# A change to a kernel

A Trainium2 kernel in Tile for eight cores. Each change is traced through the code before it is run; then its result is given, and at the end why.

## The inputs

From the reference program:

~~~python
kernel_name = 'mk_seq_preln_d1_jaxref_r8_22c363'
~~~

The reference program's inputs, by name, type and shape, before any split over the cores:

~~~text
L0_attn_tokens: bfloat16 [32, 256, 128]
L0_attn_norm_w: bfloat16 [128]
L0_attn_Wq: bfloat16 [128, 1024]
L0_attn_Wkv: bfloat16 [128, 2048]
L0_attn_Wo: bfloat16 [1024, 128]
L0_attn_q_gamma: bfloat16 [16, 64]
L0_attn_k_gamma: bfloat16 [16, 64]
L0_ffn_w1: bfloat16 [512, 128]
L0_ffn_b1: bfloat16 [512]
L0_ffn_w2: bfloat16 [128, 512]
L0_ffn_b2: bfloat16 [128]
~~~

## The kernel

This version passes the check below.

~~~python
from concourse import mybir
import concourse.bass as bass
from concourse.masks import make_identity
AF = mybir.ActivationFunctionType
ALU = mybir.AluOpType
AX = mybir.AxisListType
BF = mybir.dt.bfloat16
F16 = mybir.dt.float16
F32 = mybir.dt.float32
I32 = mybir.dt.int32
NB = 4
H = 16
DH = 64
SCL = 64.0 / 50.0
CAP = 50.0 / 8.0
EPS_LN = 1e-5
EPS_RMS = 1.1920929e-07
def input_shard_spec():
    return {"L0_attn_tokens": (("core_a", "core_b", "hbm"), None, None)}
def newton_rsqrt(nc, pool, y, x, shape, iters=2, tag="nr"):
    s = pool.tile(shape, I32, name=tag + "_s")
    t = pool.tile(shape, F32, name=tag + "_t")
    cur = pool.tile(shape, F32, name=tag + "_y")
    nc.vector.tensor_scalar(s[:], x.bitcast(I32), 1, None, op0=ALU.logical_shift_right)
    nc.vector.tensor_scalar(cur[:].bitcast(I32), s[:], -1.0, float(0x5F3759DF), op0=ALU.mult, op1=ALU.add)
    for k in range(iters):
        nc.vector.scalar_tensor_tensor(t[:], x, -0.5, cur[:], op0=ALU.mult, op1=ALU.mult)
        nc.vector.tensor_tensor(t[:], t[:], cur[:], op=ALU.mult)
        dst = y if k == iters - 1 else cur[:]
        nc.vector.scalar_tensor_tensor(dst, t[:], 1.5, cur[:], op0=ALU.add, op1=ALU.mult)
def kernel(tc, ins, outs):
    nc = tc.nc
    tokens = ins["L0_attn_tokens"]
    out = outs[0]
    from contextlib import ExitStack
    with ExitStack() as es:
        cst = es.enter_context(tc.tile_pool(name="cst", bufs=1))
        wk = es.enter_context(tc.tile_pool(name="wk", bufs=2))
        pp = es.enter_context(tc.tile_pool(name="pp", bufs=2))
        ps_s = es.enter_context(tc.tile_pool(name="ps_s", bufs=2, space=bass.MemoryType.PSUM))
        ps_o = es.enter_context(tc.tile_pool(name="ps_o", bufs=1, space=bass.MemoryType.PSUM))
        ps_m = es.enter_context(tc.tile_pool(name="ps_m", bufs=2, space=bass.MemoryType.PSUM))
        x = cst.tile([128, NB, 2, 128], BF, name="x")
        for b in range(NB):
            nc.sync.dma_start(out=x[:, b], in_=tokens[b].rearrange("(p t) d -> p t d", t=2))
        wq = cst.tile([128, 1024], BF, name="wq")
        wkv = cst.tile([128, 2048], BF, name="wkv")
        nc.scalar.dma_start(out=wq[:], in_=ins["L0_attn_Wq"][:, :])
        nc.scalar.dma_start(out=wkv[:], in_=ins["L0_attn_Wkv"][:, :])
        nw = cst.tile([128, 1], BF, name="nw")
        nc.sync.dma_start(out=nw[:], in_=ins["L0_attn_norm_w"][:].rearrange("(p f) -> p f", f=1))
        gall = cst.tile([32, 64], BF, name="gall")
        nc.sync.dma_start(out=gall[0:16, :], in_=ins["L0_attn_q_gamma"][:, :])
        nc.sync.dma_start(out=gall[16:32, :], in_=ins["L0_attn_k_gamma"][:, :])
        wo = cst.tile([128, 8, 128], BF, name="wo")
        nc.sync.dma_start(out=wo[:], in_=ins["L0_attn_Wo"][:, :].rearrange("(c p) d -> p c d", p=128))
        w1 = cst.tile([128, 4, 128], BF, name="w1")
        nc.sync.dma_start(out=w1[:], in_=ins["L0_ffn_w1"][:, :].rearrange("(c p) d -> p c d", p=128))
        w2 = cst.tile([128, 512], BF, name="w2")
        nc.sync.dma_start(out=w2[:], in_=ins["L0_ffn_w2"][:, :])
        b1 = cst.tile([128, 4], BF, name="b1")
        nc.sync.dma_start(out=b1[:], in_=ins["L0_ffn_b1"][:].rearrange("(c p) -> p c", p=128))
        b2 = cst.tile([1, 128], BF, name="b2")
        nc.sync.dma_start(out=b2[:], in_=ins["L0_ffn_b2"][:].rearrange("(f p) -> f p", f=1))
        ident = cst.tile([128, 128], BF, name="ident")
        make_identity(nc, ident[:])
        ones2 = cst.tile([128, 2], BF, name="ones2")
        nc.gpsimd.memset(ones2[:], 0.0)
        nc.gpsimd.memset(ones2[0:64, 0:1], 1.0)
        nc.gpsimd.memset(ones2[64:128, 1:2], 1.0)
        ones1 = cst.tile([1, 128], BF, name="ones1")
        nc.gpsimd.memset(ones1[:], 1.0)
        ncap = cst.tile([128, 1], F32, name="ncap")
        nc.gpsimd.memset(ncap[:], -CAP)
        g1 = cst.tile([32, 64], F32, name="g1")
        nc.gpsimd.tensor_scalar(g1[:], gall[:], 1.0, None, op0=ALU.add)
        sel = cst.tile([32, 32, 64], BF, name="sel")
        nc.gpsimd.tensor_copy(sel[:], g1[:].unsqueeze(1).to_broadcast([32, 32, 64]))
        nc.gpsimd.affine_select(out=sel[:], in_=sel[:], pattern=[[-1, 32], [0, 64]], compare_op=ALU.is_equal,
                                fill=0.0, base=0, channel_multiplier=1)
        st = cst.tile([128, 8, 6], F32, name="st")
        mv = cst.tile([128, 8, 2], F32, name="mv")
        xn = cst.tile([128, 8, 128], BF, name="xn")
        xnT = cst.tile([128, 8, 128], BF, name="xnT")
        rs = cst.tile([128, 8], F32, name="rs")
        vv = cst.tile([128, 8], F32, name="vv")
        for t in range(8):
            nc.vector.bn_stats(st[:, t, :], x[:, t // 2, t % 2, :])
        for t in range(8):
            nc.vector.bn_aggr(mv[:, t, :], st[:, t, :])
        nc.vector.tensor_scalar(vv[:], mv[:, :, 1], 1.0 + EPS_RMS, EPS_RMS * EPS_LN, op0=ALU.mult, op1=ALU.add)
        newton_rsqrt(nc, wk, rs[:], vv[:], [128, 8], iters=3, tag="n8")
        for t in range(8):
            nc.vector.tensor_scalar(xn[:, t], x[:, t // 2, t % 2, :], mv[:, t, 0:1], rs[:, t:t + 1],
                                    op0=ALU.subtract, op1=ALU.mult)
        nwf = cst.tile([128, 1], F32, name="nwf")
        nc.vector.tensor_copy(nwf[:], nw[:])
        for g in range(2):
            pt = ps_m.tile([128, 512], BF, name="mmb", tag="mm")
            for k in range(4):
                nc.tensor.transpose(pt[:, 128 * k:128 * k + 128], xn[:, 4 * g + k], ident[:])
            nc.vector.tensor_scalar(xnT[:, 4 * g:4 * g + 4].rearrange("p a b -> p (a b)"), pt[:], nwf[:, 0:1], None,
                                    op0=ALU.mult)
        sg1 = cst.tile([128, 4, 128], BF, name="sg1")
        nc.scalar.sign(sg1[:], w1[:])
        sg2 = cst.tile([128, 512], BF, name="sg2")
        nc.scalar.sign(sg2[:], w2[:])
        al1 = cst.tile([128, 4], F32, name="al1")
        al2 = cst.tile([128, 1], F32, name="al2")
        nc.vector.tensor_reduce(al1[:], w1[:], op=ALU.add, axis=AX.X, apply_absolute_value=True)
        nc.vector.tensor_reduce(al2[:], w2[:], op=ALU.add, axis=AX.X, apply_absolute_value=True)
        nc.vector.tensor_scalar(al1[:], al1[:], 1.0 / 128.0, None, op0=ALU.mult)
        nc.vector.tensor_scalar(al2[:], al2[:], 1.0 / 512.0, None, op0=ALU.mult)
        bw2 = cst.tile([128, 512], BF, name="bw2")
        nc.vector.tensor_scalar(bw2[:], sg2[:], al2[:, 0:1], None, op0=ALU.mult)
        b1f = cst.tile([128, 4], F32, name="b1f")
        nc.vector.tensor_copy(b1f[:], b1[:])
        w1T = cst.tile([128, 4, 128], BF, name="w1T")
        w2T = cst.tile([128, 4, 128], BF, name="w2T")
        qk = cst.tile([128, NB, 16, 256], BF, name="qk")
        v = cst.tile([128, NB, 2, H, 65], BF, name="v")
        nc.gpsimd.memset(v[:, :, :, :, 64:65], 1.0)
        x1 = cst.tile([128, 8, 128], F32, name="x1")
        x2T = cst.tile([128, 8, 128], BF, name="x2T")
        def project(b):
            rhs = xnT[:, 2 * b:2 * b + 2].rearrange("p a b -> p (a b)")
            raw = wk.tile([128, 16, 256], BF, name="raw")
            sq = wk.tile([128, 16, 256], BF, name="sq")
            for g in range(8):
                pt = ps_m.tile([128, 2, 256], F32, name="mm", tag="mm")
                for k in range(2):
                    c = 2 * g + k
                    w = wq[:, 128 * c:128 * c + 128] if c < 8 else wkv[:, 128 * (c - 8):128 * (c - 8) + 128]
                    nc.tensor.matmul(pt[:, k], w, rhs, start=True, stop=True)
                nc.vector.tensor_copy(raw[:, 2 * g:2 * g + 2], pt[:])
                nc.gpsimd.tensor_tensor(sq[:, 2 * g:2 * g + 2], raw[:, 2 * g:2 * g + 2], raw[:, 2 * g:2 * g + 2], op=ALU.mult)
            ss = ps_m.tile([128, 2, 32], F32, name="mms", tag="mm")
            for t in range(2):
                for c in range(16):
                    nc.tensor.matmul(ss[:, t, 2 * c:2 * c + 2], sq[:, c, 128 * t:128 * t + 128], ones2[:], start=True, stop=True)
            sv = wk.tile([128, 2, 32], F32, name="sv")
            nc.vector.tensor_scalar(sv[:], ss[:], 1e-24, None, op0=ALU.max)
            r = wk.tile([128, 2, 32], BF, name="r")
            newton_rsqrt(nc, wk, r[:], sv[:], [128, 2, 32], iters=2, tag="n64")
            rp = ps_m.tile([32, 2, 128], BF, name="mmr", tag="mm")
            for t in range(2):
                nc.tensor.transpose(rp[:, t], r[:, t], ident[:])
            rT = wk.tile([32, 256], BF, name="rT")
            nc.vector.tensor_copy(rT[:], rp[:].rearrange("p a b -> p (a b)"))
            for g in range(8):
                pt = ps_m.tile([128, 2, 256], F32, name="mm", tag="mm")
                for k in range(2):
                    c = 2 * g + k
                    nc.tensor.matmul(pt[:, k], sel[:, 2 * c:2 * c + 2, :].rearrange("p a b -> p (a b)"), rT[:], start=True, stop=True)
                nc.vector.tensor_tensor(qk[:, b, 2 * g:2 * g + 2], raw[:, 2 * g:2 * g + 2], pt[:], op=ALU.mult)
            for t in range(2):
                for g in range(2):
                    pt = ps_m.tile([128, 8, 64], F32, name="mmv", tag="mm")
                    nc.tensor.matmul(pt[:].rearrange("p a b -> p (a b)"), xnT[:, 2 * b + t], wkv[:, 1024 + 512 * g:1536 + 512 * g],
                                     start=True, stop=True)
                    nc.vector.tensor_copy(v[:, b, t, 8 * g:8 * g + 8, 0:64], pt[:])
        def scores(b, g):
            tt = pp.tile([128, 4, 1024], F16, name="tt")
            pT = pp.tile([128, 4, 2, 2, 256], BF, name="pT")
            for k in range(4):
                c = 4 * g + k
                sp = ps_s.tile([128, 2, 2, 256], F32, name="sp")
                for jt in range(2):
                    for h2 in range(2):
                        lo = 64 * h2
                        nc.tensor.matmul(sp[:, h2, jt], qk[lo:lo + 64, b, 8 + c, 128 * jt:128 * jt + 128],
                                         qk[lo:lo + 64, b, c, :], start=True, stop=True)
                nc.scalar.activation(tt[:, k], sp[:].rearrange("p a b c -> p (a b c)"), AF.Tanh, scale=SCL)
            nc.scalar.activation(pT[:].rearrange("p a b c d -> p (a b c d)"), tt[:].rearrange("p a b -> p (a b)"),
                                 AF.Exp, bias=ncap[:, 0:1], scale=CAP)
            return pT
        oTs = {}
        def values(b, g, pT):
            for it in range(2):
                op = ps_o.tile([128, 2, 512], F32, name="op")
                for k in range(8):
                    dst = op[:, k // 4, 65 * (k % 4):65 * (k % 4) + 65]
                    for jt in range(2):
                        nc.tensor.matmul(dst, pT[:, k // 2, k % 2, jt, 128 * it:128 * it + 128], v[:, b, jt, 8 * g + k, :],
                                         start=(jt == 0), stop=(jt == 1))
                o4 = op[:, :, 0:260].rearrange("p a (h d) -> p a h d", h=4)
                rd = wk.tile([128, 2, 4], F32, name="rd")
                nc.vector.reciprocal(rd[:], o4[:, :, :, 64])
                on = wk.tile([128, 2, 4, 64], BF, name="on")
                nc.vector.tensor_tensor(on[:], o4[:, :, :, 0:64], rd[:].unsqueeze(3).to_broadcast([128, 2, 4, 64]), op=ALU.mult)
                tp = ps_m.tile([128, 4, 128], BF, name="mmt", tag="mm")
                onf = on[:].rearrange("p a h d -> p (a h d)")
                for k in range(4):
                    nc.tensor.transpose(tp[:, k], onf[:, 128 * k:128 * k + 128], ident[:])
                if (b, it) not in oTs:
                    oTs[(b, it)] = wk.tile([128, 8, 128], BF, name=f"oT{it}")
                nc.vector.tensor_copy(oTs[(b, it)][:, 4 * g:4 * g + 4], tp[:])
        def attn_out(b):
            for it in range(2):
                t = 2 * b + it
                oT = oTs[(b, it)]
                ap = ps_m.tile([128, 128], F32, name="mma", tag="mm")
                for c in range(8):
                    nc.tensor.matmul(ap[:], oT[:, c], wo[:, c], start=(c == 0), stop=(c == 7))
                nc.vector.tensor_tensor(x1[:, t], ap[:], x[:, b, it, :], op=ALU.add)
                s6 = wk.tile([128, 6], F32, name="s6")
                nc.vector.bn_stats(s6[:], x1[:, t])
                m2 = wk.tile([128, 2], F32, name="m2")
                nc.vector.bn_aggr(m2[:], s6[:])
                ve = wk.tile([128, 1], F32, name="ve")
                nc.vector.tensor_scalar(ve[:], m2[:, 1:2], EPS_LN, None, op0=ALU.add)
                r2 = wk.tile([128, 1], F32, name="r2")
                newton_rsqrt(nc, wk, r2[:], ve[:], [128, 1], iters=3, tag="n1")
                x2 = wk.tile([128, 128], BF, name="x2")
                nc.vector.tensor_scalar(x2[:], x1[:, t], m2[:, 0:1], r2[:, 0:1], op0=ALU.subtract, op1=ALU.mult)
                tp = ps_m.tile([128, 128], BF, name="mmx", tag="mm")
                nc.tensor.transpose(tp[:], x2[:], ident[:])
                nc.vector.tensor_copy(x2T[:, t], tp[:])
        def ffn(bs):
            n = 256 * len(bs)
            t0 = 2 * bs[0]
            hT = wk.tile([128, 4, 512], BF, name="hT")
            for c in range(4):
                pt = ps_m.tile([128, 512], F32, name="mmh", tag="mm")
                nc.tensor.matmul(pt[:, 0:n], w1T[:, c], x2T[:, t0:t0 + 2 * len(bs)].rearrange("p a b -> p (a b)"), start=True, stop=True)
                nc.scalar.activation(hT[:, c, 0:n], pt[:, 0:n], AF.Gelu, bias=b1f[:, c:c + 1], scale=al1[:, c:c + 1])
            fin = wk.tile([128, 4, 128], BF, name="fin")
            for k in range(2 * len(bs)):
                pt = ps_m.tile([128, 128], F32, name="mmf", tag="mm")
                nc.tensor.matmul(pt[:], ones1[:], b2[:], start=True, stop=False)
                for c in range(4):
                    nc.tensor.matmul(pt[:], hT[:, c, 128 * k:128 * k + 128], w2T[:, c], start=False, stop=(c == 3))
                nc.vector.tensor_tensor(fin[:, k], pt[:], x1[:, t0 + k], op=ALU.add)
            return fin
        project(0)
        for src, dstT in ((sg1, w1T), (bw2, w2T)):
            pt = ps_m.tile([128, 4, 128], BF, name="mmw", tag="mm")
            for k in range(4):
                nc.tensor.transpose(pt[:, k], src[:, k] if src is sg1 else src[:, 128 * k:128 * k + 128], ident[:])
            nc.vector.tensor_copy(dstT[:], pt[:])
        prev = None
        for b in range(NB):
            for g in range(2):
                cur = (b, g, scores(b, g))
                if g == 0 and b + 1 < NB:
                    project(b + 1)
                if prev is not None:
                    values(*prev)
                    if prev[1] == 1:
                        attn_out(prev[0])
                prev = cur
        values(*prev)
        attn_out(prev[0])
        every = cst.tile([128, 2, 8, 512], BF, name="every")
        for half in range(2):
            fin = ffn([2 * half, 2 * half + 1])
            with tc.collective(replica_groups=[list(range(8))], shared_outs=[every[:, half]], sems=1) as cc:
                (recv,) = cc.sems
                inc = cc.remote_dma_broadcast_einops(every[:, half], fin[:].rearrange("p a b -> p (a b)"), remote_sem=recv, repeat="R p f -> S p R f")
                cc.wait_inc(recv, 16, acquire=[every[:, half]])
            for bb in range(2):
                b = 2 * half + bb
                nc.sync.dma_start(out=out.rearrange("(r b) (p t) d -> b p r (t d)", r=8, t=2)[b],
                                  in_=every[:, half, :, 256 * bb:256 * bb + 256])
~~~

## The check

Each version is built for the chip and then run in the instruction-level simulator with its race detector on. The run must end, and the outputs must be finite and agree with the reference within bounds. A version can fail by a data race, a semaphore race, a deadlock, NaN or inf, wrong values, a read of memory that it has not written, or a refusal by the build. The simulator fills memory that was never written with NaN and refuses most reads of bytes that still belong to an earlier tile. Tile gives a tile its slot at its first write; tiles of one tag take their slots in the order in which the code first writes them, while other ready work may be reordered; a deadlock over slots is found when the kernel is built.

## Change 1, to the kernel above

~~~diff
--- before.py
+++ after.py
@@ -1,3 +1,4 @@
+from contextlib import ExitStack
 from concourse import mybir
 import concourse.bass as bass
 from concourse.masks import make_identity
@@ -10,73 +11,89 @@
 I32 = mybir.dt.int32
 NB = 4
 H = 16
-DH = 64
 SCL = 64.0 / 50.0
 CAP = 50.0 / 8.0
 EPS_LN = 1e-5
 EPS_RMS = 1.1920929e-07
+GMIN = 2.0 ** -20
 def input_shard_spec():
     return {"L0_attn_tokens": (("core_a", "core_b", "hbm"), None, None)}
-def newton_rsqrt(nc, pool, y, x, shape, iters=2, tag="nr"):
+def rsqrt_newton(nc, pool, y, x, shape, iters, tag, eng="v"):
     s = pool.tile(shape, I32, name=tag + "_s")
     t = pool.tile(shape, F32, name=tag + "_t")
     cur = pool.tile(shape, F32, name=tag + "_y")
     nc.vector.tensor_scalar(s[:], x.bitcast(I32), 1, None, op0=ALU.logical_shift_right)
     nc.vector.tensor_scalar(cur[:].bitcast(I32), s[:], -1.0, float(0x5F3759DF), op0=ALU.mult, op1=ALU.add)
     for k in range(iters):
-        nc.vector.scalar_tensor_tensor(t[:], x, -0.5, cur[:], op0=ALU.mult, op1=ALU.mult)
-        nc.vector.tensor_tensor(t[:], t[:], cur[:], op=ALU.mult)
         dst = y if k == iters - 1 else cur[:]
-        nc.vector.scalar_tensor_tensor(dst, t[:], 1.5, cur[:], op0=ALU.add, op1=ALU.mult)
+        if eng == "v":
+            nc.vector.scalar_tensor_tensor(t[:], x, -0.5, cur[:], op0=ALU.mult, op1=ALU.mult)
+            nc.vector.tensor_tensor(t[:], t[:], cur[:], op=ALU.mult)
+            nc.vector.scalar_tensor_tensor(dst, t[:], 1.5, cur[:], op0=ALU.add, op1=ALU.mult)
+        else:
+            nc.gpsimd.tensor_tensor(t[:], x, cur[:], op=ALU.mult)
+            nc.gpsimd.tensor_tensor(t[:], t[:], cur[:], op=ALU.mult)
+            nc.gpsimd.tensor_scalar(t[:], t[:], -0.5, 1.5, op0=ALU.mult, op1=ALU.add)
+            nc.gpsimd.tensor_tensor(dst, t[:], cur[:], op=ALU.mult)
 def kernel(tc, ins, outs):
     nc = tc.nc
     tokens = ins["L0_attn_tokens"]
     out = outs[0]
-    from contextlib import ExitStack
     with ExitStack() as es:
         cst = es.enter_context(tc.tile_pool(name="cst", bufs=1))
         wk = es.enter_context(tc.tile_pool(name="wk", bufs=2))
         pp = es.enter_context(tc.tile_pool(name="pp", bufs=2))
+        dr = es.enter_context(tc.tile_pool(name="dr", bufs=2, space=bass.MemoryType.DRAM))
         ps_s = es.enter_context(tc.tile_pool(name="ps_s", bufs=2, space=bass.MemoryType.PSUM))
         ps_o = es.enter_context(tc.tile_pool(name="ps_o", bufs=1, space=bass.MemoryType.PSUM))
         ps_m = es.enter_context(tc.tile_pool(name="ps_m", bufs=2, space=bass.MemoryType.PSUM))
         x = cst.tile([128, NB, 2, 128], BF, name="x")
-        for b in range(NB):
+        wq = cst.tile([128, 1024], BF, name="wq")
+        wk_raw = cst.tile([128, 1024], BF, name="wk_raw")
+        wv = cst.tile([128, 1024], BF, name="wv")
+        gq = cst.tile([128, 1024], BF, name="gq")
+        gk = cst.tile([128, 1024], BF, name="gk")
+        gpart = cst.tile([128, 2, 8], BF, name="gpart")
+        nw = cst.tile([128, 1], BF, name="nw")
+        wo = cst.tile([128, 8, 128], BF, name="wo")
+        w1 = cst.tile([128, 4, 128], BF, name="w1")
+        w2 = cst.tile([128, 512], BF, name="w2")
+        b1 = cst.tile([128, 4], BF, name="b1")
+        b2 = cst.tile([1, 128], BF, name="b2")
+        def flat_bcast(ap):
+            f = ap[:, :].flatten()
+            return f.unsqueeze(0).to_broadcast([128, 1024])
+        nc.sync.dma_start(out=x[:, 0], in_=tokens[0].rearrange("(p t) d -> p t d", t=2))
+        nc.scalar.dma_start(out=wk_raw[:], in_=ins["L0_attn_Wkv"][:, 0:1024])
+        nc.gpsimd.dma_start(out=nw[:], in_=ins["L0_attn_norm_w"][:].rearrange("(p f) -> p f", f=1))
+        nc.sync.dma_start(out=gq[:], in_=flat_bcast(ins["L0_attn_q_gamma"]))
+        nc.gpsimd.dma_start(out=gk[:], in_=flat_bcast(ins["L0_attn_k_gamma"]))
+        nc.scalar.dma_start(out=wq[:], in_=ins["L0_attn_Wq"][:, :])
+        nc.sync.dma_start(out=wv[:], in_=ins["L0_attn_Wkv"][:, 1024:2048])
+        for j, nm in enumerate(("L0_attn_q_gamma", "L0_attn_k_gamma")):
+            nc.gpsimd.dma_start(out=gpart[:, j], in_=ins[nm][:, :].rearrange("(c two) d -> (two d) c", two=2))
+        for b in range(1, NB):
             nc.sync.dma_start(out=x[:, b], in_=tokens[b].rearrange("(p t) d -> p t d", t=2))
-        wq = cst.tile([128, 1024], BF, name="wq")
-        wkv = cst.tile([128, 2048], BF, name="wkv")
-        nc.scalar.dma_start(out=wq[:], in_=ins["L0_attn_Wq"][:, :])
-        nc.scalar.dma_start(out=wkv[:], in_=ins["L0_attn_Wkv"][:, :])
-        nw = cst.tile([128, 1], BF, name="nw")
-        nc.sync.dma_start(out=nw[:], in_=ins["L0_attn_norm_w"][:].rearrange("(p f) -> p f", f=1))
-        gall = cst.tile([32, 64], BF, name="gall")
-        nc.sync.dma_start(out=gall[0:16, :], in_=ins["L0_attn_q_gamma"][:, :])
-        nc.sync.dma_start(out=gall[16:32, :], in_=ins["L0_attn_k_gamma"][:, :])
-        wo = cst.tile([128, 8, 128], BF, name="wo")
+        nc.scalar.dma_start(out=w1[:], in_=ins["L0_ffn_w1"][:, :].rearrange("(c p) d -> p c d", p=128))
+        nc.sync.dma_start(out=w2[:], in_=ins["L0_ffn_w2"][:, :])
         nc.sync.dma_start(out=wo[:], in_=ins["L0_attn_Wo"][:, :].rearrange("(c p) d -> p c d", p=128))
-        w1 = cst.tile([128, 4, 128], BF, name="w1")
-        nc.sync.dma_start(out=w1[:], in_=ins["L0_ffn_w1"][:, :].rearrange("(c p) d -> p c d", p=128))
-        w2 = cst.tile([128, 512], BF, name="w2")
-        nc.sync.dma_start(out=w2[:], in_=ins["L0_ffn_w2"][:, :])
-        b1 = cst.tile([128, 4], BF, name="b1")
-        nc.sync.dma_start(out=b1[:], in_=ins["L0_ffn_b1"][:].rearrange("(c p) -> p c", p=128))
-        b2 = cst.tile([1, 128], BF, name="b2")
-        nc.sync.dma_start(out=b2[:], in_=ins["L0_ffn_b2"][:].rearrange("(f p) -> f p", f=1))
+        nc.gpsimd.dma_start(out=b1[:], in_=ins["L0_ffn_b1"][:].rearrange("(c p) -> p c", p=128))
+        nc.gpsimd.dma_start(out=b2[:], in_=ins["L0_ffn_b2"][:].rearrange("(f p) -> f p", f=1))
         ident = cst.tile([128, 128], BF, name="ident")
         make_identity(nc, ident[:])
-        ones2 = cst.tile([128, 2], BF, name="ones2")
-        nc.gpsimd.memset(ones2[:], 0.0)
-        nc.gpsimd.memset(ones2[0:64, 0:1], 1.0)
-        nc.gpsimd.memset(ones2[64:128, 1:2], 1.0)
+        ncap = cst.tile([128, 1], F32, name="ncap")
+        nc.vector.memset(ncap[:], -CAP)
+        erms = cst.tile([128, 1], F32, name="erms")
+        nc.vector.memset(erms[:], EPS_RMS * EPS_LN)
         ones1 = cst.tile([1, 128], BF, name="ones1")
-        nc.gpsimd.memset(ones1[:], 1.0)
-        ncap = cst.tile([128, 1], F32, name="ncap")
-        nc.gpsimd.memset(ncap[:], -CAP)
-        g1 = cst.tile([32, 64], F32, name="g1")
-        nc.gpsimd.tensor_scalar(g1[:], gall[:], 1.0, None, op0=ALU.add)
-        sel = cst.tile([32, 32, 64], BF, name="sel")
-        nc.gpsimd.tensor_copy(sel[:], g1[:].unsqueeze(1).to_broadcast([32, 32, 64]))
-        nc.gpsimd.affine_select(out=sel[:], in_=sel[:], pattern=[[-1, 32], [0, 64]], compare_op=ALU.is_equal,
+        nc.vector.memset(ones1[:], 1.0)
+        wsum = cst.tile([128, 8, 2, 2], BF, name="wsum")
+        nc.vector.memset(wsum[:], 0.0)
+        nc.vector.memset(wsum[0:64, :, 0, 0:1], 1.0)
+        nc.vector.memset(wsum[64:128, :, 0, 1:2], 1.0)
+        sel = cst.tile([16, 16, 64], BF, name="sel")
+        nc.gpsimd.memset(sel[:], 1.0)
+        nc.gpsimd.affine_select(out=sel[:], in_=sel[:], pattern=[[-1, 16], [0, 64]], compare_op=ALU.is_equal,
                                 fill=0.0, base=0, channel_multiplier=1)
         st = cst.tile([128, 8, 6], F32, name="st")
         mv = cst.tile([128, 8, 2], F32, name="mv")
@@ -84,181 +101,283 @@
         xnT = cst.tile([128, 8, 128], BF, name="xnT")
         rs = cst.tile([128, 8], F32, name="rs")
         vv = cst.tile([128, 8], F32, name="vv")
-        for t in range(8):
-            nc.vector.bn_stats(st[:, t, :], x[:, t // 2, t % 2, :])
-        for t in range(8):
-            nc.vector.bn_aggr(mv[:, t, :], st[:, t, :])
-        nc.vector.tensor_scalar(vv[:], mv[:, :, 1], 1.0 + EPS_RMS, EPS_RMS * EPS_LN, op0=ALU.mult, op1=ALU.add)
-        newton_rsqrt(nc, wk, rs[:], vv[:], [128, 8], iters=3, tag="n8")
-        for t in range(8):
-            nc.vector.tensor_scalar(xn[:, t], x[:, t // 2, t % 2, :], mv[:, t, 0:1], rs[:, t:t + 1],
-                                    op0=ALU.subtract, op1=ALU.mult)
         nwf = cst.tile([128, 1], F32, name="nwf")
-        nc.vector.tensor_copy(nwf[:], nw[:])
-        for g in range(2):
-            pt = ps_m.tile([128, 512], BF, name="mmb", tag="mm")
-            for k in range(4):
-                nc.tensor.transpose(pt[:, 128 * k:128 * k + 128], xn[:, 4 * g + k], ident[:])
-            nc.vector.tensor_scalar(xnT[:, 4 * g:4 * g + 4].rearrange("p a b -> p (a b)"), pt[:], nwf[:, 0:1], None,
-                                    op0=ALU.mult)
-        sg1 = cst.tile([128, 4, 128], BF, name="sg1")
-        nc.scalar.sign(sg1[:], w1[:])
-        sg2 = cst.tile([128, 512], BF, name="sg2")
-        nc.scalar.sign(sg2[:], w2[:])
-        al1 = cst.tile([128, 4], F32, name="al1")
-        al2 = cst.tile([128, 1], F32, name="al2")
-        nc.vector.tensor_reduce(al1[:], w1[:], op=ALU.add, axis=AX.X, apply_absolute_value=True)
-        nc.vector.tensor_reduce(al2[:], w2[:], op=ALU.add, axis=AX.X, apply_absolute_value=True)
-        nc.vector.tensor_scalar(al1[:], al1[:], 1.0 / 128.0, None, op0=ALU.mult)
-        nc.vector.tensor_scalar(al2[:], al2[:], 1.0 / 512.0, None, op0=ALU.mult)
-        bw2 = cst.tile([128, 512], BF, name="bw2")
-        nc.vector.tensor_scalar(bw2[:], sg2[:], al2[:, 0:1], None, op0=ALU.mult)
-        b1f = cst.tile([128, 4], F32, name="b1f")
-        nc.vector.tensor_copy(b1f[:], b1[:])
-        w1T = cst.tile([128, 4, 128], BF, name="w1T")
-        w2T = cst.tile([128, 4, 128], BF, name="w2T")
-        qk = cst.tile([128, NB, 16, 256], BF, name="qk")
-        v = cst.tile([128, NB, 2, H, 65], BF, name="v")
-        nc.gpsimd.memset(v[:, :, :, :, 64:65], 1.0)
+        def norm1(t0, n, fast):
+            for t in range(t0, t0 + n):
+                nc.vector.bn_stats(st[:, t, :], x[:, t // 2, t % 2, :])
+            for t in range(t0, t0 + n):
+                nc.vector.bn_aggr(mv[:, t, :], st[:, t, :])
+            if fast:
+                nc.scalar.activation(vv[:, t0:t0 + n], mv[:, t0:t0 + n, 1], AF.Sqrt, scale=1.0 + EPS_RMS, bias=erms[:, 0:1])
+                nc.vector.reciprocal(rs[:, t0:t0 + n], vv[:, t0:t0 + n])
+            else:
+                nc.vector.tensor_scalar(vv[:, t0:t0 + n], mv[:, t0:t0 + n, 1], 1.0 + EPS_RMS, EPS_RMS * EPS_LN, op0=ALU.mult, op1=ALU.add)
+                rsqrt_newton(nc, wk, rs[:, t0:t0 + n], vv[:, t0:t0 + n], [128, n], 3, "n1", eng="p")
+            for t in range(t0, t0 + n):
+                nc.vector.tensor_scalar(xn[:, t], x[:, t // 2, t % 2, :], mv[:, t, 0:1], rs[:, t:t + 1],
+                                        op0=ALU.subtract, op1=ALU.mult)
+            for t in range(t0, t0 + n, 2):
+                pt = ps_m.tile([128, 256], BF, name="mmb", tag="mm")
+                for k in range(2):
+                    nc.tensor.transpose(pt[:, 128 * k:128 * k + 128], xn[:, t + k], ident[:])
+                nc.vector.tensor_scalar(xnT[:, t:t + 2].rearrange("p a b -> p (a b)"), pt[:], nwf[:, 0:1], None, op0=ALU.mult)
+        g = cst.tile([128, 1024], BF, name="g")
+        wkg = cst.tile([128, 1024], BF, name="wkg")
+        gp = cst.tile([128, 8], F32, name="gp")
+        gz = cst.tile([128, 8], F32, name="gz")
+        def fold_gamma():
+            g1 = cst.tile([128, 1024], F32, name="g1")
+            gz1 = cst.tile([128, 1024], F32, name="gz1")
+            nc.vector.tensor_scalar(gk[:], gk[:], 1.0, None, op0=ALU.add)
+            nc.vector.scalar_tensor_tensor(g1[:], gq[:], 1.0, gk[:], op0=ALU.add, op1=ALU.mult)
+            nc.vector.tensor_scalar(gz1[:], g1[:], 0.0, GMIN, op0=ALU.is_equal, op1=ALU.mult)
+            nc.vector.tensor_tensor(g[:], g1[:], gz1[:], op=ALU.add)
+            nc.vector.tensor_tensor(wkg[:], wk_raw[:], g[:], op=ALU.mult)
+            gkp = cst.tile([128, 8], BF, name="gkp")
+            nc.vector.tensor_scalar(gkp[:], gpart[:, 1], 1.0, None, op0=ALU.add)
+            nc.vector.scalar_tensor_tensor(gp[:], gpart[:, 0], 1.0, gkp[:], op0=ALU.add, op1=ALU.mult)
+            nc.vector.tensor_scalar(gz[:], gp[:], 0.0, GMIN, op0=ALU.is_equal, op1=ALU.mult)
+            gb = cst.tile([128, 8], BF, name="gb")
+            nc.vector.tensor_tensor(gb[:], gp[:], gz[:], op=ALU.add)
+            nc.vector.tensor_tensor(gp[:], gb[:], gb[:], op=ALU.mult)
+            nc.vector.reciprocal(gp[:], gp[:])
+            nc.vector.tensor_copy(wsum[0:64, :, 1, 0], gp[0:64])
+            nc.vector.tensor_copy(wsum[64:128, :, 1, 1], gp[64:128])
+        qks, vs = {}, {}
+        def qk_of(b):
+            if b not in qks:
+                qks[b] = wk.tile([128, 8, 2, 256], BF, name="qk")
+            return qks[b]
+        def v_of(b):
+            if b not in vs:
+                vs[b] = wk.tile([128, 2, H, 65], BF, name="v")
+                nc.gpsimd.memset(vs[b][:, :, :, 64:65], 1.0)
+            return vs[b]
         x1 = cst.tile([128, 8, 128], F32, name="x1")
         x2T = cst.tile([128, 8, 128], BF, name="x2T")
-        def project(b):
+        raws, sqs = {}, {}
+        def w_of(c, j):
+            return (wkg if j else wq)[:, 128 * c:128 * c + 128]
+        def proj_tile(b, c, evac="v", square="p"):
             rhs = xnT[:, 2 * b:2 * b + 2].rearrange("p a b -> p (a b)")
-            raw = wk.tile([128, 16, 256], BF, name="raw")
-            sq = wk.tile([128, 16, 256], BF, name="sq")
-            for g in range(8):
-                pt = ps_m.tile([128, 2, 256], F32, name="mm", tag="mm")
-                for k in range(2):
-                    c = 2 * g + k
-                    w = wq[:, 128 * c:128 * c + 128] if c < 8 else wkv[:, 128 * (c - 8):128 * (c - 8) + 128]
-                    nc.tensor.matmul(pt[:, k], w, rhs, start=True, stop=True)
-                nc.vector.tensor_copy(raw[:, 2 * g:2 * g + 2], pt[:])
-                nc.gpsimd.tensor_tensor(sq[:, 2 * g:2 * g + 2], raw[:, 2 * g:2 * g + 2], raw[:, 2 * g:2 * g + 2], op=ALU.mult)
-            ss = ps_m.tile([128, 2, 32], F32, name="mms", tag="mm")
+            if b not in raws:
+                raws[b] = wk.tile([128, 8, 2, 256], BF, name="raw")
+                sqs[b] = wk.tile([128, 8, 2, 256], BF, name="sq")
+            raw, sq = raws[b], sqs[b]
+            pt = ps_m.tile([128, 2, 256], F32, name="mm", tag="mm")
+            for j in range(2):
+                nc.tensor.matmul(pt[:, j], w_of(c, j), rhs, start=True, stop=True)
+            if evac == "v":
+                nc.vector.tensor_copy(raw[:, c], pt[:])
+            else:
+                nc.scalar.copy(raw[:, c], pt[:])
+            if square == "a":
+                nc.scalar.square(sq[:, c], pt[:])
+            else:
+                nc.gpsimd.tensor_tensor(sq[:, c], raw[:, c], raw[:, c], op=ALU.mult)
+        def head_norm(b, c0, n, fast):
+            sq = sqs[b]
+            ss = ps_m.tile([128, 2, n, 2, 2], F32, name="mms", tag="mm")
             for t in range(2):
-                for c in range(16):
-                    nc.tensor.matmul(ss[:, t, 2 * c:2 * c + 2], sq[:, c, 128 * t:128 * t + 128], ones2[:], start=True, stop=True)
-            sv = wk.tile([128, 2, 32], F32, name="sv")
-            nc.vector.tensor_scalar(sv[:], ss[:], 1e-24, None, op0=ALU.max)
-            r = wk.tile([128, 2, 32], BF, name="r")
-            newton_rsqrt(nc, wk, r[:], sv[:], [128, 2, 32], iters=2, tag="n64")
-            rp = ps_m.tile([32, 2, 128], BF, name="mmr", tag="mm")
+                for c in range(n):
+                    for j in range(2):
+                        nc.tensor.matmul(ss[:, t, c, j], sq[:, c0 + c, j, 128 * t:128 * t + 128], wsum[:, c0 + c, j], start=True, stop=True)
+            ssf = ss[:].rearrange("p a b c d -> p (a b c d)")
+            m = 8 * n
+            sv = wk.tile([128, m], F32, name=f"sv{m}")
+            nc.vector.tensor_scalar(sv[:], ssf, 1e-24, None, op0=ALU.max)
+            r = wk.tile([128, 2, 4 * n], BF, name=f"r{m}")
+            rf = r[:].rearrange("p a b -> p (a b)")
+            if fast:
+                sd = wk.tile([128, m], F32, name=f"sd{m}")
+                nc.scalar.sqrt(sd[:], sv[:])
+                with nc.allow_low_precision(reason="bf16 scale"):
+                    nc.vector.reciprocal(rf, sd[:])
+            else:
+                rsqrt_newton(nc, wk, rf, sv[:], [128, m], 2, f"n{m}")
+            rp = ps_m.tile([4 * n, 2, 128], BF, name=f"mmr{n}", tag="mm")
             for t in range(2):
                 nc.tensor.transpose(rp[:, t], r[:, t], ident[:])
-            rT = wk.tile([32, 256], BF, name="rT")
+            rT = wk.tile([4 * n, 256], BF, name=f"rT{n}")
             nc.vector.tensor_copy(rT[:], rp[:].rearrange("p a b -> p (a b)"))
-            for g in range(8):
+            return rT
+        def scale_psum(b, c0, n, rT):
+            for c in range(n):
                 pt = ps_m.tile([128, 2, 256], F32, name="mm", tag="mm")
-                for k in range(2):
-                    c = 2 * g + k
-                    nc.tensor.matmul(pt[:, k], sel[:, 2 * c:2 * c + 2, :].rearrange("p a b -> p (a b)"), rT[:], start=True, stop=True)
-                nc.vector.tensor_tensor(qk[:, b, 2 * g:2 * g + 2], raw[:, 2 * g:2 * g + 2], pt[:], op=ALU.mult)
-            for t in range(2):
-                for g in range(2):
-                    pt = ps_m.tile([128, 8, 64], F32, name="mmv", tag="mm")
-                    nc.tensor.matmul(pt[:].rearrange("p a b -> p (a b)"), xnT[:, 2 * b + t], wkv[:, 1024 + 512 * g:1536 + 512 * g],
-                                     start=True, stop=True)
-                    nc.vector.tensor_copy(v[:, b, t, 8 * g:8 * g + 8, 0:64], pt[:])
-        def scores(b, g):
-            tt = pp.tile([128, 4, 1024], F16, name="tt")
-            pT = pp.tile([128, 4, 2, 2, 256], BF, name="pT")
+                for j in range(2):
+                    o = 4 * c + 2 * j
+                    nc.tensor.matmul(pt[:, j], sel[:, o:o + 2, :].rearrange("p a b -> p (a b)"), rT[:], start=True, stop=True)
+                nc.vector.tensor_tensor(qk_of(b)[:, c0 + c], raws[b][:, c0 + c], pt[:], op=ALU.mult)
+        def bcast_dma(rT):
+            rd = dr.tile([32, 256], BF, name="rdram")
+            nc.sync.dma_start(out=rd[:], in_=rT[:])
+            R = wk.tile([128, 16, 256], BF, name="R")
+            for h2 in range(2):
+                src = rd[:].rearrange("(c h) t -> h c t", h=2)[h2].unsqueeze(0).to_broadcast([64, 16, 256])
+                nc.sync.dma_start(out=R[64 * h2:64 * h2 + 64], in_=src)
+            return R
+        def scale_sbuf(b, c0, n, R, eng):
+            eng.tensor_tensor(qk_of(b)[:, c0:c0 + n].rearrange("p a b c -> p (a b c)"),
+                              raws[b][:, c0:c0 + n].rearrange("p a b c -> p (a b c)"),
+                              R[:, 2 * c0:2 * c0 + 2 * n].rearrange("p a b -> p (a b)"), op=ALU.mult)
+        def v_tile(b, t, gg, eng="v"):
+            pt = ps_m.tile([128, 8, 64], F32, name="mmv", tag="mm")
+            nc.tensor.matmul(pt[:].rearrange("p a b -> p (a b)"), xnT[:, 2 * b + t], wv[:, 512 * gg:512 * gg + 512],
+                             start=True, stop=True)
+            if eng == "v":
+                nc.vector.tensor_copy(v_of(b)[:, t, 8 * gg:8 * gg + 8, 0:64], pt[:])
+            else:
+                nc.scalar.copy(v_of(b)[:, t, 8 * gg:8 * gg + 8, 0:64], pt[:])
+        tts, pTs = {}, {}
+        def score_tile(b, gg, k):
+            if k == 0:
+                tts[b, gg] = pp.tile([128, 4, 1024], F16, name="tt")
+                pTs[b, gg] = pp.tile([128, 4, 2, 2, 256], BF, name="pT")
+            c = 4 * gg + k
+            sp = ps_s.tile([128, 2, 2, 256], F32, name="sp")
+            for jt in range(2):
+                for h2 in range(2):
+                    lo = 64 * h2
+                    nc.tensor.matmul(sp[:, h2, jt], qk_of(b)[lo:lo + 64, c, 1, 128 * jt:128 * jt + 128],
+                                     qk_of(b)[lo:lo + 64, c, 0, :], start=True, stop=True)
+            nc.scalar.activation(tts[b, gg][:, k], sp[:].rearrange("p a b c -> p (a b c)"), AF.Tanh, scale=SCL)
+        def exp_tile(b, gg):
+            nc.scalar.activation(pTs[b, gg][:].rearrange("p a b c d -> p (a b c d)"),
+                                 tts[b, gg][:].rearrange("p a b -> p (a b)"), AF.Exp, bias=ncap[:, 0:1], scale=CAP)
+        oTs = {}
+        def values(b, gg, it):
+            pT = pTs[b, gg]
+            op = ps_o.tile([128, 2, 512], F32, name="op")
+            for k in range(8):
+                dst = op[:, k // 4, 65 * (k % 4):65 * (k % 4) + 65]
+                for jt in range(2):
+                    nc.tensor.matmul(dst, pT[:, k // 2, k % 2, jt, 128 * it:128 * it + 128], v_of(b)[:, jt, 8 * gg + k, :],
+                                     start=(jt == 0), stop=(jt == 1))
+            o4 = op[:, :, 0:260].rearrange("p a (h d) -> p a h d", h=4)
+            rd = wk.tile([128, 2, 4], F32, name="rd")
+            nc.vector.reciprocal(rd[:], o4[:, :, :, 64])
+            on = wk.tile([128, 2, 4, 64], BF, name="on")
+            nc.vector.tensor_tensor(on[:], o4[:, :, :, 0:64], rd[:].unsqueeze(3).to_broadcast([128, 2, 4, 64]), op=ALU.mult)
+            tp = ps_m.tile([128, 4, 128], BF, name="mmt", tag="mm")
+            onf = on[:].rearrange("p a h d -> p (a h d)")
             for k in range(4):
-                c = 4 * g + k
-                sp = ps_s.tile([128, 2, 2, 256], F32, name="sp")
-                for jt in range(2):
-                    for h2 in range(2):
-                        lo = 64 * h2
-                        nc.tensor.matmul(sp[:, h2, jt], qk[lo:lo + 64, b, 8 + c, 128 * jt:128 * jt + 128],
-                                         qk[lo:lo + 64, b, c, :], start=True, stop=True)
-                nc.scalar.activation(tt[:, k], sp[:].rearrange("p a b c -> p (a b c)"), AF.Tanh, scale=SCL)
-            nc.scalar.activation(pT[:].rearrange("p a b c d -> p (a b c d)"), tt[:].rearrange("p a b -> p (a b)"),
-                                 AF.Exp, bias=ncap[:, 0:1], scale=CAP)
-            return pT
-        oTs = {}
-        def values(b, g, pT):
-            for it in range(2):
-                op = ps_o.tile([128, 2, 512], F32, name="op")
-                for k in range(8):
-                    dst = op[:, k // 4, 65 * (k % 4):65 * (k % 4) + 65]
-                    for jt in range(2):
-                        nc.tensor.matmul(dst, pT[:, k // 2, k % 2, jt, 128 * it:128 * it + 128], v[:, b, jt, 8 * g + k, :],
-                                         start=(jt == 0), stop=(jt == 1))
-                o4 = op[:, :, 0:260].rearrange("p a (h d) -> p a h d", h=4)
-                rd = wk.tile([128, 2, 4], F32, name="rd")
-                nc.vector.reciprocal(rd[:], o4[:, :, :, 64])
-                on = wk.tile([128, 2, 4, 64], BF, name="on")
-                nc.vector.tensor_tensor(on[:], o4[:, :, :, 0:64], rd[:].unsqueeze(3).to_broadcast([128, 2, 4, 64]), op=ALU.mult)
-                tp = ps_m.tile([128, 4, 128], BF, name="mmt", tag="mm")
-                onf = on[:].rearrange("p a h d -> p (a h d)")
-                for k in range(4):
-                    nc.tensor.transpose(tp[:, k], onf[:, 128 * k:128 * k + 128], ident[:])
-                if (b, it) not in oTs:
-                    oTs[(b, it)] = wk.tile([128, 8, 128], BF, name=f"oT{it}")
-                nc.vector.tensor_copy(oTs[(b, it)][:, 4 * g:4 * g + 4], tp[:])
-        def attn_out(b):
+                nc.tensor.transpose(tp[:, k], onf[:, 128 * k:128 * k + 128], ident[:])
+            if (b, it) not in oTs:
+                oTs[(b, it)] = wk.tile([128, 8, 128], BF, name=f"oT{it}")
+            nc.vector.tensor_copy(oTs[(b, it)][:, 4 * gg:4 * gg + 4], tp[:])
+        def attn_out(b, eng):
+            m2 = wk.tile([128, 2, 2], F32, name="m2")
             for it in range(2):
                 t = 2 * b + it
-                oT = oTs[(b, it)]
                 ap = ps_m.tile([128, 128], F32, name="mma", tag="mm")
                 for c in range(8):
-                    nc.tensor.matmul(ap[:], oT[:, c], wo[:, c], start=(c == 0), stop=(c == 7))
+                    nc.tensor.matmul(ap[:], oTs[(b, it)][:, c], wo[:, c], start=(c == 0), stop=(c == 7))
                 nc.vector.tensor_tensor(x1[:, t], ap[:], x[:, b, it, :], op=ALU.add)
                 s6 = wk.tile([128, 6], F32, name="s6")
                 nc.vector.bn_stats(s6[:], x1[:, t])
-                m2 = wk.tile([128, 2], F32, name="m2")
-                nc.vector.bn_aggr(m2[:], s6[:])
-                ve = wk.tile([128, 1], F32, name="ve")
-                nc.vector.tensor_scalar(ve[:], m2[:, 1:2], EPS_LN, None, op0=ALU.add)
-                r2 = wk.tile([128, 1], F32, name="r2")
-                newton_rsqrt(nc, wk, r2[:], ve[:], [128, 1], iters=3, tag="n1")
+                nc.vector.bn_aggr(m2[:, it], s6[:])
+            ve = wk.tile([128, 2], F32, name="ve")
+            nc.vector.tensor_scalar(ve[:], m2[:, :, 1], EPS_LN, None, op0=ALU.add)
+            r2 = wk.tile([128, 2], F32, name="r2")
+            rsqrt_newton(nc, wk, r2[:], ve[:], [128, 2], 3, "n2", eng=eng)
+            tp = ps_m.tile([128, 2, 128], BF, name="mmx", tag="mm")
+            for it in range(2):
                 x2 = wk.tile([128, 128], BF, name="x2")
-                nc.vector.tensor_scalar(x2[:], x1[:, t], m2[:, 0:1], r2[:, 0:1], op0=ALU.subtract, op1=ALU.mult)
-                tp = ps_m.tile([128, 128], BF, name="mmx", tag="mm")
-                nc.tensor.transpose(tp[:], x2[:], ident[:])
-                nc.vector.tensor_copy(x2T[:, t], tp[:])
-        def ffn(bs):
-            n = 256 * len(bs)
-            t0 = 2 * bs[0]
-            hT = wk.tile([128, 4, 512], BF, name="hT")
+                nc.vector.tensor_scalar(x2[:], x1[:, 2 * b + it], m2[:, it, 0:1], r2[:, it:it + 1], op0=ALU.subtract, op1=ALU.mult)
+                nc.tensor.transpose(tp[:, it], x2[:], ident[:])
+            nc.vector.tensor_copy(x2T[:, 2 * b:2 * b + 2], tp[:])
+        sg1 = cst.tile([128, 4, 128], BF, name="sg1")
+        sg2 = cst.tile([128, 512], BF, name="sg2")
+        al1 = cst.tile([128, 4], F32, name="al1")
+        al2 = cst.tile([128, 1], F32, name="al2")
+        bw2 = cst.tile([128, 512], BF, name="bw2")
+        b1f = cst.tile([128, 4], F32, name="b1f")
+        w1T = cst.tile([128, 4, 128], BF, name="w1T")
+        w2T = cst.tile([128, 4, 128], BF, name="w2T")
+        def ffn_weights():
+            nc.scalar.sign(sg1[:], w1[:])
+            nc.scalar.sign(sg2[:], w2[:])
+            nc.vector.tensor_reduce(al1[:], w1[:], op=ALU.add, axis=AX.X, apply_absolute_value=True)
+            nc.vector.tensor_reduce(al2[:], w2[:], op=ALU.add, axis=AX.X, apply_absolute_value=True)
+            nc.vector.tensor_scalar(al1[:], al1[:], 1.0 / 128.0, None, op0=ALU.mult)
+            nc.vector.tensor_scalar(al2[:], al2[:], 1.0 / 512.0, None, op0=ALU.mult)
+            nc.vector.tensor_scalar(bw2[:], sg2[:], al2[:, 0:1], None, op0=ALU.mult)
+            nc.vector.tensor_copy(b1f[:], b1[:])
+        def ffn_transposes():
+            for src, dstT in ((sg1, w1T), (bw2, w2T)):
+                pt = ps_m.tile([128, 4, 128], BF, name="mmw", tag="mm")
+                for k in range(4):
+                    nc.tensor.transpose(pt[:, k], src[:, k] if src is sg1 else src[:, 128 * k:128 * k + 128], ident[:])
+                nc.vector.tensor_copy(dstT[:], pt[:])
+        every = cst.tile([128, NB, 8, 256], BF, name="every")
+        def ffn(b):
+            hT = wk.tile([128, 4, 256], BF, name="hT")
             for c in range(4):
-                pt = ps_m.tile([128, 512], F32, name="mmh", tag="mm")
-                nc.tensor.matmul(pt[:, 0:n], w1T[:, c], x2T[:, t0:t0 + 2 * len(bs)].rearrange("p a b -> p (a b)"), start=True, stop=True)
-                nc.scalar.activation(hT[:, c, 0:n], pt[:, 0:n], AF.Gelu, bias=b1f[:, c:c + 1], scale=al1[:, c:c + 1])
-            fin = wk.tile([128, 4, 128], BF, name="fin")
-            for k in range(2 * len(bs)):
+                pt = ps_m.tile([128, 256], F32, name="mmh", tag="mm")
+                nc.tensor.matmul(pt[:], w1T[:, c], x2T[:, 2 * b:2 * b + 2].rearrange("p a b -> p (a b)"), start=True, stop=True)
+                nc.scalar.activation(hT[:, c], pt[:], AF.Gelu, bias=b1f[:, c:c + 1], scale=al1[:, c:c + 1])
+            fin = wk.tile([128, 2, 128], BF, name="fin")
+            for k in range(2):
                 pt = ps_m.tile([128, 128], F32, name="mmf", tag="mm")
                 nc.tensor.matmul(pt[:], ones1[:], b2[:], start=True, stop=False)
                 for c in range(4):
                     nc.tensor.matmul(pt[:], hT[:, c, 128 * k:128 * k + 128], w2T[:, c], start=False, stop=(c == 3))
-                nc.vector.tensor_tensor(fin[:, k], pt[:], x1[:, t0 + k], op=ALU.add)
-            return fin
-        project(0)
-        for src, dstT in ((sg1, w1T), (bw2, w2T)):
-            pt = ps_m.tile([128, 4, 128], BF, name="mmw", tag="mm")
+                nc.vector.tensor_tensor(fin[:, k], pt[:], x1[:, 2 * b + k], op=ALU.add)
+            with tc.collective(replica_groups=[list(range(8))], shared_outs=[every[:, b]], sems=1) as cc:
+                (recv,) = cc.sems
+                cc.remote_dma_broadcast_einops(every[:, b], fin[:].rearrange("p a b -> p (a b)"), remote_sem=recv, repeat="R p f -> S p R f")
+                cc.wait_inc(recv, 16, acquire=[every[:, b]])
+            nc.sync.dma_start(out=out.rearrange("(r b) (p t) d -> b p r (t d)", r=8, t=2)[b], in_=every[:, b])
+        nc.vector.tensor_copy(nwf[:], nw[:])
+        norm1(0, 2, True)
+        fold_gamma()
+        for c in range(4):
+            proj_tile(0, c, "v", "a")
+        rT0 = head_norm(0, 0, 4, True)
+        scale_psum(0, 0, 4, rT0)
+        for t in range(2):
+            v_tile(0, t, 0, "a")
+        for c in range(4, 8):
+            proj_tile(0, c, "a", "p")
+        for t in range(2):
+            v_tile(0, t, 1, "a")
+        Rs = {}
+        def P2(b):
+            Rs[b] = bcast_dma(head_norm(b, 0, 8, False))
+        def C(b, c0, n, eng):
+            scale_sbuf(b, c0, n, Rs[b], eng)
+        bg = {}
+        def add(b, gg, k, f, *a):
+            bg.setdefault((b, gg, k), []).append((f, a))
+        add(0, 0, 0, lambda: scale_psum(0, 4, 4, head_norm(0, 4, 4, False)))
+        add(0, 0, 1, norm1, 2, 6, False)
+        add(0, 0, 3, ffn_weights)
+        add(0, 1, 3, ffn_transposes)
+        for b in range(1, NB):
+            for i in range(8):
+                add(b - 1, 0, i // 2, proj_tile, b, i)
+            add(b - 1, 0, 3, P2, b)
+            for t in range(2):
+                for gg in range(2):
+                    add(b - 1, 1, 1, v_tile, b, t, gg)
+            for c0 in (0, 2, 4, 6):
+                add(b - 1, 1, 2, C, b, c0, 2, nc.gpsimd if c0 in (4, 6) else nc.vector)
+        units = [(b, gg) for b in range(NB) for gg in range(2)]
+        prev = None
+        for u in units:
             for k in range(4):
-                nc.tensor.transpose(pt[:, k], src[:, k] if src is sg1 else src[:, 128 * k:128 * k + 128], ident[:])
-            nc.vector.tensor_copy(dstT[:], pt[:])
-        prev = None
+                score_tile(*u, k)
+                if prev is not None:
+                    if k < 2:
+                        values(*prev, k)
+                    if k == 2 and prev[1] == 1:
+                        attn_out(prev[0], "p")
+                for f, a in bg.get((*u, k), []):
+                    f(*a)
+            exp_tile(*u)
+            prev = u
+        for it in range(2):
+            values(*prev, it)
+        attn_out(prev[0], "v")
         for b in range(NB):
-            for g in range(2):
-                cur = (b, g, scores(b, g))
-                if g == 0 and b + 1 < NB:
-                    project(b + 1)
-                if prev is not None:
-                    values(*prev)
-                    if prev[1] == 1:
-                        attn_out(prev[0])
-                prev = cur
-        values(*prev)
-        attn_out(prev[0])
-        every = cst.tile([128, 2, 8, 512], BF, name="every")
-        for half in range(2):
-            fin = ffn([2 * half, 2 * half + 1])
-            with tc.collective(replica_groups=[list(range(8))], shared_outs=[every[:, half]], sems=1) as cc:
-                (recv,) = cc.sems
-                inc = cc.remote_dma_broadcast_einops(every[:, half], fin[:].rearrange("p a b -> p (a b)"), remote_sem=recv, repeat="R p f -> S p R f")
-                cc.wait_inc(recv, 16, acquire=[every[:, half]])
-            for bb in range(2):
-                b = 2 * half + bb
-                nc.sync.dma_start(out=out.rearrange("(r b) (p t) d -> b p r (t d)", r=8, t=2)[b],
-                                  in_=every[:, half, :, 256 * bb:256 * bb + 256])
+            ffn(b)
~~~

### Trace

1. The hunks in order.
 - Header: `ExitStack` import moves, `DH` goes, `GMIN` is added. `rsqrt_newton` gains `eng`.
 - Pools and loads: a DRAM pool `dr` (`bufs=2`). `wkv` splits into `wk_raw` and `wv`; `gq`, `gk`, `gpart` are loaded. `ones2` becomes `wsum`; `sel` becomes [16,16,64].
 - `norm1(t0, n, fast)` replaces the whole-batch layer norm and writes `xn`, `rs`, `vv`, `xnT` for tokens t0..t0+n-1. `fold_gamma` builds `wkg` and `wsum`.
 - `qk` and `v` become per-batch tiles in `wk` (2 slots). `project` splits into `proj_tile`, `head_norm`, `scale_psum`, `bcast_dma`, `scale_sbuf`, `v_tile`.
 - `scores` and `values` split into tiles; `attn_out` pairs both token tiles; FFN and collective become per batch.
 - The schedule becomes a table `bg` keyed (b, gg, k).

2. Helper legality. The "p" branch runs four GpSimd ops on SBUF tiles `x`, `t`, `cur`, `y`. The two seed ops stay on Vector. The Trainium skill's PSUM page forbids GpSimd any PSUM operand. In `proj_tile` the "p" square reads `raw`, not `pt`, and `scale_sbuf` on GpSimd reads `raws` and `R`, all SBUF. No illegal operand there.

3. PSUM space: `sp` is 2*2*256*4 = 4096 bytes, two banks, times 2 slots = 4. `op` is 2 banks, one slot. Tag "mm" is at most 2048 bytes, 2 slots. Total 4+2+2 = 8 banks, the whole of PSUM and no more.

4. SBUF space. `cst`: x 2048, five 2048-byte weight/gamma tiles 10240, wo 2048, w1 and w2 2048, ident 256, sel 2048, xn and xnT 4096, g and wkg 4096, g1 and gz1 8192, x1 4096, x2T 2048, sg1/sg2/bw2/w1T/w2T 5120, every 16384: 62720 plus about 1500 of small tiles. `wk`: qk, raw, sq, R at 8192 each, v 4160, oT0/oT1 4096, hT 2048, on 1024, two rT 1024, fin 512, x2 256, smalls near 2200: about 48100, doubled 96200. `pp`: (8192+8192)*2 = 32768. Sum about 193000 bytes, near 188 KiB, well under the roughly 208 KiB usable. It fits.

5. Folded gamma. The key side multiplies `wk_raw` by g = (1+gq)(1+gk), and the k sum of squares uses weights 1/g² from `gpart`. Partition index (two d) with column c matches flat feature 128c+64two+d. Both halves of `wsum[:, :, 1, ...]` are written by the two `tensor_copy` lines, after the zero memset. `fold_gamma()` is called before `proj_tile(0, 0)`. Agreement of the rounding is handled by going through bf16 `gb`. Nothing is unwritten.

6. Slot order for `qk`, `v`, `raw`. qk0 is first written by `scale_psum(0, 0, 4, rT0)`; qk1 at (0,1,2); qk2 at (1,1,2), after the last `score_tile(0,1,3)` reading qk0. v2 is first written at (1,1,1), after `values(0,1,*)` at (1,0,0..1). raw2 is first written at (1,0,0); raw0's last reader is the (0,0,0) `scale_psum`. Each new slot waits only on earlier code, so no cycle is visible.

7. "mm" slots: in `head_norm`, `ss` is read into `sv` before `rp` is written. `scale_psum` uses one tile per trip. In `attn_out`, both `ap` tiles are consumed before `tp`. No tile is held while two more are demanded.

8. DRAM bounce: `rd` [32,256] is written from `rT` and read by two DMAs, `R` halves 0:64 and 64:128. Row index 4c+2j+h splits as (2c+j, h), matching `R[:, 2*c0:...]` against raw's (c, j). The Trainium skill's DMA page says a DMA reading what an earlier one wrote needs its completion semaphore. `rd` is a Tile tile, and these accesses go through it, so its dependency tracking gives the wait.

9. Now the table. Before the loop: `norm1(0, 2, True)`. With t0=0, n=2, its last line writes `xnT[:, t:t + 2]` for t=0 only, that is columns 0..1 of 8. `proj_tile(0, c)` reads `xnT[:, 0:2]`: written. `v_tile(0, t, ...)` reads `xnT[:, 0]` and `xnT[:, 1]`: written.

10. Remaining columns: who writes `xnT[:, 2:8]`? Only `add(0, 0, 1, norm1, 2, 6, False)`, which is key (0,0,1). The projections for batch 1 come from `add(b - 1, 0, i // 2, proj_tile, b, i)` with b=1: i=0,1 give key (0,0,0); i=2,3 give (0,0,1); i=4,5 (0,0,2); i=6,7 (0,0,3).

11. Running the loop by hand, u=(0,0), k=0: `score_tile(0,0,0)` runs; `prev` is None; then bg[(0,0,0)] runs as the list [scale_psum lambda, proj_tile(1,0), proj_tile(1,1)]. `proj_tile(1,0)` takes `rhs = xnT[:, 2:4]` and issues `nc.tensor.matmul(pt[:, j], w_of(c, j), rhs, ...)`. At this point in the code, columns 2 and 3 have no writer.

12. Could reordering save it? Tile's dependencies are drawn from program order: the read in `proj_tile(1,0)` comes before the write in `norm1(2,6)`, so the pair is write-after-read. The later write is made to wait for the matmul, never the opposite. Thus every schedule has the matmul read first.

13. Could those bytes hold data anyway? `xnT` is in `cst` with one slot, and no earlier statement touches columns 2..7; no memset covers it. The two iterations at (0,0,1) follow `norm1` in the list, since `norm1` was added before the b loop, so only i=0 and i=1 are hit. At (1,0,0), b=2 reads `xnT[:, 4:6]`, written at (0,0,1) already. The fault is exactly two projection tiles, four matmuls.

14. Is the result masked? `raw[:, 0..1]` of batch 1 would carry it into `sq`, `ss`, `r`, and `qk` for heads 0..3. The following `tensor_scalar(sv, ssf, 1e-24, max)` does not make the values right, since `raw` itself is multiplied in `scale_sbuf`. So the reading cannot be harmless.

15. Other places after the finding. `P2(1)` at (0,0,3) follows all eight projections. `ffn_weights` at (0,0,3) precedes `ffn_transposes` at (0,1,3). `attn_out(0)` falls at (1,0,2), after both `values(0,1,it)`. The four collectives each use their own slice of `every` and own `recv`, awaited with 16 and acquire before the output DMA. No second fault appears there. Whether `flatten()` is accepted on a DRAM view depends on a builder line that is not printed.

16. Weighing. The read of `xnT[:, 2:4]` by `proj_tile(1,0)` and `proj_tile(1,1)` is certain on every schedule, and comes before any output. The memory is never-written SBUF, filled with NaN, so NaN would be the alternative way to name it; the direct form is a read of memory not written. The forecast is failure by that read.

Verdict before the run: it reads memory that it has not written, or goes out of bounds (chance of passing: 3 in 100).

### Result

The version read memory that it had not written, or went out of bounds.

~~~text
concourse.bass_interp.WorkerFailure: Worker process crashed during simulation: 1 (exit code 1), 2 (exit code 1), 3 (exit code 1), 4 (exit code 1), 5 (exit code 1), 6 (exit code 1), 7 (exit code 1), 8 (exit code 1)
Worker 1 raised RuntimeError: Attempt to read data for sbuf tensor xnT_165 (id: 28) accessed memory that's uninitialized
(The other workers' errors are in this exception's `raised`, and on stderr.)
~~~

## Trying a fix

Steps 10 to 13 found this: the message's `xnT_165` (id 28) is `xnT`, whose columns 2:4 `proj_tile(1, 0)` reads under key (0, 0, 0), one key before `norm1(2, 6, False)`. That call is placed under the same key, ahead of the projections.

~~~diff
--- before.py
+++ after.py
@@ -351,5 +351,5 @@
             bg.setdefault((b, gg, k), []).append((f, a))
         add(0, 0, 0, lambda: scale_psum(0, 4, 4, head_norm(0, 4, 4, False)))
-        add(0, 0, 1, norm1, 2, 6, False)
+        add(0, 0, 0, norm1, 2, 6, False)
         add(0, 0, 3, ffn_weights)
         add(0, 1, 3, ffn_transposes)
~~~

The list for (0, 0, 0) becomes the `scale_psum` lambda, `norm1`, then `proj_tile(1, 0)` and `proj_tile(1, 1)`, so columns 2 to 7 are written before any read. No tile is added, and the three `mmb` tiles are used in turn. The chief hidden risk is the tail: four collectives instead of two, with `fin` in two slots, so its third write must wait for the first send. That risk looks moderate. Chance of passing: 80 in 100.

The patched version passed the check.

The passing run confirms that moving `norm1(2, 6, False)` to key (0, 0, 0), ahead of batch 1's projections, cures the fault; the patched version was not run on a chip. Those reads need only columns 2 and 3; the patch moves the whole call, so the norms of batches 2 and 3, first read under key (1, 0, 0) and later, are issued earlier as well. It gives up issuing `score_tile(0, 0, 1)` ahead of this `norm1`. Moving `proj_tile(1, 0)` and `proj_tile(1, 1)` to key (0, 0, 1), where `norm1` stands first in the list, would give these reads their writer too (not run). The run also passed with the four collectives and reused `fin` slots that the forecast doubted.

## Why change 1 failed

The rule comes from the language of Tile: dependencies follow the order in which the code issues accesses, so a read issued before its writer is never made to wait for it. Before the change, all eight slices of `xnT` were written ahead of `project(0)`. A chip would be harmed: the matmuls would consume whatever bytes SBUF held and carry them into batch 1's keys and queries (not run).

The trace in hindsight. The forecast was right. Steps 10 and 11 decided it, by setting the keys of reader and writer side by side, and step 12 ruled out rescue by reordering. The recounts agree: 62720 bytes for the listed `cst` tiles, 32768 for `pp`, eight PSUM banks, and four early matmuls from two tiles. Step 15's open doubt about `flatten()` was settled by the failing run itself, which got past the build into simulation; the patched version keeps that line and passed.

To carry over. When a whole-tensor producer is split and part of it moves into a keyed schedule, list for each key which slices its consumers read and confirm that the writer is issued before them: ahead of the loop, under an earlier key, or earlier in the same list.
